# A change to a kernel

A Trainium2 kernel in raw Bass. Each change is traced through the code before it is run; then its result is given, and at the end why.

## The inputs

The reference program's inputs, by name, type and shape:

~~~text
x: float32 [4, 96, 56, 56]
L0_conv_w_qkv: float32 [144, 96]
L0_conv_w_proj: float32 [96, 48]
L0_conv_b_proj: float32 [96]
L1_conv_w_in: float32 [384, 96]
L1_conv_conv_w: float32 [192, 1, 3, 3]
L1_conv_conv_b: float32 [192]
L1_conv_x_proj_weight: float32 [8, 38, 192]
L1_conv_dt_projs_weight: float32 [8, 192, 6]
L1_conv_dt_projs_bias: float32 [8, 192]
L1_conv_A_logs: float32 [1536, 16]
L1_conv_Ds: float32 [1536]
L1_conv_ln_w: float32 [192]
L1_conv_ln_b: float32 [192]
L1_conv_w_out: float32 [96, 192]
L2_conv_w1: float32 [192, 96]
L2_conv_b1: float32 [192]
L2_conv_w2: float32 [96, 192]
L2_conv_b2: float32 [96]
L2_conv_ln_w: float32 [96]
L2_conv_ln_b: float32 [96]
L3_conv_in_proj_w: float32 [384, 96]
L3_conv_conv_w: float32 [192, 1, 3, 3]
L3_conv_conv_b: float32 [192]
L3_conv_x_proj_w: float32 [4, 38, 192]
L3_conv_dt_proj_w: float32 [4, 192, 6]
L3_conv_dt_proj_b: float32 [4, 192]
L3_conv_A_log: float32 [4, 192, 16]
L3_conv_Ds: float32 [4, 192]
L3_conv_ln_g: float32 [192]
L3_conv_ln_b: float32 [192]
L3_conv_c1_w: float32 [384, 192, 1, 1]
L3_conv_c1_b: float32 [384]
L3_conv_bn1_g: float32 [384]
L3_conv_bn1_b: float32 [384]
L3_conv_bn1_m: float32 [384]
L3_conv_bn1_v: float32 [384]
L3_conv_c2_w: float32 [384, 1, 3, 3]
L3_conv_c2_b: float32 [384]
L3_conv_bn2_g: float32 [384]
L3_conv_bn2_b: float32 [384]
L3_conv_bn2_m: float32 [384]
L3_conv_bn2_v: float32 [384]
L3_conv_c3_w: float32 [96, 384, 1, 1]
L3_conv_c3_b: float32 [96]
L3_conv_se1_w: float32 [48, 96]
L3_conv_se1_b: float32 [48]
L3_conv_se2_w: float32 [96, 48]
L3_conv_se2_b: float32 [96]
~~~

## The kernel

This version passes the check below. Parts that the changes do not touch are left out, as marked.

~~~python
from contextlib import ExitStack
import numpy as np
import concourse.bass as bass
from concourse import mybir
F32 = mybir.dt.float32
BF16 = mybir.dt.bfloat16
ALU = mybir.AluOpType
ACT = mybir.ActivationFunctionType
AX = mybir.AxisListType
H = W = 56
L = H * W
T = 448
NT = L // T
# ... lines 14 to 17 left out
        self.nc, self.D, self.names = nc, D, 0
        self.PS = ctx.enter_context(nc.psum_tensor("PS", [128, 8, 512], F32))
# ... lines 20 to 57 left out
def prologue(chip, ctx, D):
# ... lines 59 to 65 left out
    with ExitStack() as c2:
# ... lines 67 to 85 left out
        def none(e):
            pass
# ... lines 88 to 112 left out
def prep_at(n):
# ... lines 114 to 117 left out
    if at < 14:
        return ("sum", b + 1, at // 2) if at % 2 == 0 else None
# ... lines 120 to 128 left out
def ring_uses():
    n, freed = {}, {"act": 0, "dve": 0}
    def use(by, *key):
        n[key] = len(n), by, freed[by]
        freed[by] += 1
# ... lines 134 to 154 left out
def attention(chip, K, D, src, dst, scr):
    PS = chip.PS
# ... lines 157 to 159 left out
    with ExitStack() as ctx:
# ... lines 161 to 191 left out
        scaled, summed = sems("scaled"), sems("summed")
# ... lines 193 to 201 left out
        def pe(e):
# ... lines 203 to 220 left out
            def values(b, i):
                room("v", b, i)
                for j, t in enumerate(range(*V_PAIRS[i])):
# ... lines 224 to 253 left out
            def pv(m):
# ... lines 255 to 262 left out
                for i, t in enumerate(slot_tiles(pi)):
# ... lines 264 to 283 left out
            for n in range(NSTEP):
# ... lines 285 to 290 left out
                for i, t in enumerate(slot_tiles(at % 13)):
# ... lines 292 to 303 left out
                if item:
# ... lines 305 to 307 left out
                    elif what == "qk":
                        qk(b, i)
                    elif what == "v":
# ... lines 311 to 315 left out
                elif m >= 0 and m % 13 == 12:
# ... lines 317 to 320 left out
        def act(e):
# ... lines 322 to 339 left out
            def root(b):
                e.wait_ge(full, filled("root", b, 0))
                e.activation(r_, PS[0:C, bank("root", b, 0), 0:1], ACT.Sqrt,
# ... lines 343 to 365 left out
            def rows(j):
                q0 = KT[row_tiles(j)[0]][0]
                n = sum(KT[t][1] for t in row_tiles(j))
# ... lines 369 to 398 left out
            for n in range(NSTEP):
# ... lines 400 to 411 left out
                if item:
                    what, b, i = item
                    if what == "sum":
                        add_up(b, i)
                    elif what == "mean":
                        mean(b)
                    elif what == "square":
                        square(b, i)
                    elif what == "root":
                        root(b)
                    elif what == "qk":
                        high(b, i)
                    elif what == "v":
# ... lines 425 to 432 left out
        def dve(e):
# ... lines 434 to 439 left out
            def negative(j, k):
# ... lines 441 to 451 left out
                elif k == 2:
                    e.scalar_tensor_tensor(out=mr2[:, c], in0=mr[:, c], scalar=-1.0, in1=nm[:, c, 0], op0=ALU.mult,
                                           op1=ALU.subtract).then_inc(neg, 1)
                elif k == 3:
# ... lines 456 to 502 left out
        def pool(e):
# ... lines 504 to 512 left out
            def finish(g, qc):
# ... lines 514 to 518 left out
                e.tensor_tensor(o, o, rb[:, cols], ALU.mult).then_inc(scaled, 1)
                if h == 0 and qc == 0:
                    e.wait_ge(x_ld[b % 2], 16 * (b // 2 + 1))
                e.wait_ge(scaled, NT * g + qc + 1)
# ... lines 523 to 541 left out
        def sp(e):
# ... lines 543 to 550 left out
            def stack(g):
# ... lines 552 to 557 left out
                for j, (a, c) in enumerate([(0, 0), (0, 1), (1, 0), (1, 1), (0, 2), (2, 0)]):
# ... lines 559 to 561 left out
            def denominators(g):
# ... lines 563 to 572 left out
                if g:
                    e.wait_ge(scaled, NT * g)
# ... lines 575 to 624 left out
def mirrored(off, dims, ro, rd):
    back = lambda o, ds: o + sum((k - 1) * s for s, k in ds)
# ... lines 627 to 635 left out
def taps(e, acc, pad, cw, c, t, done, group):
    o = rows8(acc)
# ... lines 638 to 646 left out
class SplitTaps:
# ... lines 648 to 660 left out
    def pool(self, e, g, acc):
        for j in range(1, 9):
# ... lines 663 to 666 left out
            e.tensor_tensor(acc, self.tmp[:, (n - 1) % self.RING, :] if j == 1 else acc, self.tmp[:, n % self.RING, :],
# ... lines 668 to 674 left out
def front(chip, K, D, lay, pair, src, xc, zd, yacc, S):
    PS, pre, w = chip.PS, lay.pre, lay.width
    groups = {who: [(c, t) for c in range(3) for t in range(NT) if FRONT_TAPS[c][t] == who] for who in "DGP"}
    tiles = [("x", t, c) for c in range(3) for t in range(NT)]
    for n, (t, c) in enumerate((t, c) for t in range(NT) for c in range(3, 6)):
# ... lines 680 to 682 left out
    with ExitStack() as ctx:
# ... lines 684 to 707 left out
        def pe(e):
# ... lines 709 to 719 left out
            for n, (kind, t, c) in enumerate(tiles):
# ... lines 721 to 735 left out
        def act(e):
            def drain(n):
# ... lines 738 to 741 left out
                elif kind == "x":
# ... lines 743 to 751 left out
            def finish(who, g):
                c, t = groups[who][g]
                if who == "D":
# ... lines 755 to 760 left out
            for i in range(2):
# ... lines 762 to 765 left out
                e.activation(r, PS[0:C, 6 + i, 0:1], ACT.Sqrt, bias=K["eps5"][0:C, :]).then_inc(gn_act, 1)
# ... lines 767 to 770 left out
            for m in range(9 * len(groups["G"])):
                g, j = divmod(m, 9)
                c, t = groups["G"][g]
# ... lines 774 to 782 left out
                for who, k in where.get(m, []):
                    finish(who, k)
            for who, k in where.get("last", []):
                finish(who, k)
        def dve(e):
# ... lines 788 to 811 left out
            for g, (c, t) in enumerate(groups["D"]):
# ... lines 813 to 816 left out
        def pool(e):
# ... lines 818 to 823 left out
            for g in range(len(groups["G"])):
                if g >= 2:
                    e.wait_ge(ready, finished_after(groups, "G", g - 2))
                split.pool(e, g, pacc[:, g % 2, :])
            if lay.dup:
                e.wait_ge(ready, len(groups["D"]) + len(groups["G"]))
# ... lines 830 to 832 left out
        def sp(e):
# ... lines 834 to 841 left out
            for n, (kind, t, c) in enumerate(tiles):
# ... lines 843 to 850 left out
def finishes(groups):
    out, last = {}, 9 * len(groups["G"]) - 1
    for who, late in (("D", 6), ("G", 4)):
        for g in range(len(groups[who])):
            m = (last + 1) * (g + 1) // len(groups[who]) + late
            out.setdefault(m if m <= last else "last", []).append((who, g))
    return out
def finished_after(groups, who, g):
    where, n = finishes(groups), 0
    for m in list(range(9 * len(groups["G"]))) + ["last"]:
        for k in where.get(m, []):
            n += 1
            if k == (who, g):
                return n
NHC, NTR, NH = 3, 3, 3
def scans(chip, K, D, lay, pair, xc, yacc, bcd, S):
    PS, pre, w = chip.PS, lay.pre, lay.width
# ... lines 868 to 887 left out
    def use(q, what, c=0):
# ... lines 889 to 893 left out
    with ExitStack() as ctx:
# ... lines 895 to 945 left out
        def pe(e):
# ... lines 947 to 987 left out
            def prepare(q, r):
# ... lines 989 to 991 left out
                elif r in (first + 1, first + 2):
                    pre_delta(q, r - first - 1)
                elif r == 6 and not ratio:
                    pre_delta(q, 2)
                elif r == 9 and not ratio:
                    total(q, 0)
            def prepare_late(q, r):
                if ratio and r == 7:
                    pre_delta(q, 2)
                elif ratio and 10 <= r < 13:
                    total(q, r - 10)
                elif not ratio and r in (10, 12):
                    total(q, r // 2 - 4)
            def gather_n(g):
                q, nn = divmod(g, 16)
                for c in range(3):
# ... lines 1008 to 1011 left out
                    elif c == on_dve(g):
# ... lines 1013 to 1015 left out
            def seed(q, c):
# ... lines 1017 to 1019 left out
                for i, p in enumerate(pieces(order, jj, w)):
# ... lines 1021 to 1039 left out
        def act(e):
# ... lines 1041 to 1114 left out
            def weight(u):
# ... lines 1116 to 1120 left out
                elif u >= NW:
# ... lines 1122 to 1187 left out
        def dve(e):
# ... lines 1189 to 1206 left out
            def prepare(q, s):
                if ratio and s == 30:
                    one_less(q)
                elif s in AFTER:
# ... lines 1211 to 1234 left out
            def scan(g, c):
# ... lines 1236 to 1243 left out
                elif g == 0 and c < 2:
# ... lines 1245 to 1252 left out
                elif c >= on_dve(g) and g >= NH:
# ... lines 1254 to 1322 left out
        def pool(e):
# ... lines 1324 to 1336 left out
            def prepare(q, r):
                if ratio and 1 <= r < 4:
                    gather(q, r - 1)
                elif ratio and 11 <= r < 14:
                    inputs(q, r - 11)
            def input1(g):
# ... lines 1343 to 1347 left out
                elif g >= NTR:
# ... lines 1349 to 1386 left out
                e.dma_start(dw[:, s], D[pre + "dw"][k]).then_inc(xp_ld[s], 16)
            def put_rows(q):
                if q >= 2:
                    e.wait_ge(t_done, 16 * (q - 1))
                e.wait_ge(x_free, use(q, "proj") + 1)
                for i in range(2):
                    e.dma_start(bcd[q % 2, :, i, :], rows[32 * i:32 * i + 32, :]).then_inc(rows_out, 16)
            def spread(g):
                q, nn = divmod(g, 16)
                if nn == 0:
                    e.wait_ge(rows_out, 32 * (q + 1))
                if g >= NBS:
                    e.wait_ge(t_done, g - NBS + 1)
                    e.wait_ge(h_done, products_before(g - NBS + 1))
                    e.wait_ge(hp_done, g - NBS + 1)
                for m in range(2):
                    e.dma_start(BC[64 * m:64 * m + 64, g % NBS],
                                bcd[q % 2, 16 * m + nn:16 * m + nn + 1].broadcast_to([64, 2, T])).then_inc(bc_ld[g % NBS], 16)
            put_rows(0)
            for g in range(min(NBS - 1, NG)):
                spread(g)
            for g in range(NG):
                q, r = divmod(g, 16)
                if q % NT == 0 and r == 0 and q // NT + 1 < NK:
                    load(q // NT + 1)
                if q + 1 < NQS and r == 4:
                    put_rows(q + 1)
                if g + NBS - 1 < NG:
                    spread(g + NBS - 1)
        chip.stage(pe, act, dve, pool, sp)
        sems.zero()
class NormGate:
    def __init__(self, chip, sb, sems, K, yacc, w, zd, pair, lg, lb):
        self.PS, self.K, self.yacc, self.w = chip.PS, K, yacc, w
        self.src, self.lg, self.lb = zd[pair], lg, lb
        self.ysum, self.sqsum = sb("ysum", [128, 2, T]), sb("sqsum", [128, 2, T])
        self.sq, self.z = sb("sq", [128, 2, 3, T]), sb("z", [128, 2, 3, T])
        self.sd, self.rs = sb("sd", [112, 2, 8]), sb("rs", [112, 2, 8])
        self.wide = sb("wide", [112, 2, 4, 128])
        self.z_ld = [sems("z_ld") for _ in range(2)]
        self.summed, self.mean_mm, self.centred = sems("summed"), sems("mean_mm"), sems("centred")
        self.squared, self.sq_summed, self.var_mm = sems("squared"), sems("sq_summed"), sems("var_mm")
        self.rooted, self.inverse, self.widened = sems("rooted"), sems("inverse"), sems("widened")
        self.spread_mm, self.scaled, self.shifted, self.gated = (sems(n) for n in ("spread_mm", "scaled", "shifted", "gated"))
    def y(self, c, t):
        return view(self.yacc, c * H * self.w + 8 * t * self.w, [[self.w, 8], [1, 56]])
    def dve_sum(self, e, t):
        s = rows8(self.ysum[:, t % 2, :])
        if t >= 2:
            e.wait_ge(self.mean_mm, t - 1)
        e.tensor_tensor(s, self.y(0, t), self.y(1, t), ALU.add).then_inc(self.summed, 1)
        e.wait_ge(self.summed, 2 * t + 1)
        e.tensor_tensor(s, s, self.y(2, t), ALU.add).then_inc(self.summed, 1)
    def pe_mean(self, e, t):
        e.wait_ge(self.summed, 2 * t + 2)
        if t:
            e.wait_ge(self.centred, t)
        e.matmul(self.PS[:, 5, 0:T], self.K["blk"][:], self.ysum[:, t % 2, :], start=True, stop=True).then_inc(self.mean_mm, 1)
    def dve_centre(self, e, t):
        e.wait_ge(self.mean_mm, t + 1)
        for c in range(3):
            a = e.tensor_tensor(self.y(c, t), self.y(c, t), rows8(self.PS[:, 5, 0:T]), ALU.subtract)
        a.then_inc(self.centred, 1)
    def act_square(self, e, t):
        e.wait_ge(self.centred, t + 1)
        if t >= 2:
            e.wait_ge(self.sq_summed, 2 * (t - 1))
        for c in range(3):
            a = e.activation(rows8(self.sq[:, t % 2, c, :]), self.y(c, t), ACT.Square)
        a.then_inc(self.squared, 1)
    def pool_sum(self, e, t):
        s = self.sqsum[:, t % 2, :]
        e.wait_ge(self.squared, t + 1)
        if t >= 2:
            e.wait_ge(self.var_mm, t - 1)
        e.tensor_tensor(s, self.sq[:, t % 2, 0, :], self.sq[:, t % 2, 1, :], ALU.add).then_inc(self.sq_summed, 1)
        e.wait_ge(self.sq_summed, 2 * t + 1)
        e.tensor_tensor(s, s, self.sq[:, t % 2, 2, :], ALU.add).then_inc(self.sq_summed, 1)
    def pe_var(self, e, t):
        e.wait_ge(self.sq_summed, 2 * t + 2)
# ... lines 1467 to 1480 stand in the diff
        if t >= 2:
            e.wait_ge(self.widened, t - 1)
        e.reciprocal(self.rs[:, t % 2, :], self.sd[:, t % 2, :]).then_inc(self.inverse, 1)
    def act_widen(self, e, t):
        e.wait_ge(self.inverse, t + 1)
        if t >= 2:
            e.wait_ge(self.spread_mm, t - 1)
        e.activation(self.wide[:, t % 2].rearrange("p q (i c) -> p (q i) c", i=2),
                     self.rs[:, t % 2, :].unsqueeze(2).broadcast_to([112, 8, 64]), ACT.Copy).then_inc(self.widened, 1)
    def pe_spread(self, e, t):
        e.wait_ge(self.widened, t + 1)
        if t:
            e.wait_ge(self.scaled, t)
        for q in range(4):
            a = e.matmul(self.PS[:, 7, 112 * q:112 * q + 112], self.wide[:, t % 2, q, :], self.K["ident"][0:112, 0:112],
                         start=True, stop=True)
        a.then_inc(self.spread_mm, 1)
    def dve_scale(self, e, t):
        e.wait_ge(self.spread_mm, t + 1)
        e.wait_ge(self.centred, t + 1)
        for c in range(3):
            y = self.y(c, t)
            a = e.scalar_tensor_tensor(out=y, in0=y, scalar=self.lg[:, c:c + 1], in1=rows8(self.PS[:, 7, 0:T]),
                                       op0=ALU.mult, op1=ALU.mult)
        a.then_inc(self.scaled, 1)
    def act_shift(self, e, t):
        e.wait_ge(self.scaled, t + 1)
        for c in range(3):
            a = e.activation(self.y(c, t), self.y(c, t), ACT.Identity, bias=self.lb[:, c:c + 1])
        a.then_inc(self.shifted, 1)
    def pool_gate(self, e, t):
        e.wait_ge(self.shifted, t + 1)
        e.wait_ge(self.z_ld[t % 2], 16 * (t // 2 + 1))
        for c in range(3):
            a = e.tensor_tensor(self.y(c, t), self.y(c, t), rows8(self.z[:, t % 2, c, :]), ALU.mult)
        a.then_inc(self.gated, 1)
    def load(self, e, t):
        if t >= 2:
            e.wait_ge(self.gated, t - 1)
        e.dma_start(self.z[:, t % 2], self.src[:, :, t * T:t * T + T]).then_inc(self.z_ld[t % 2], 16)
def halves(e, wide, src, done):
    for i in range(2):
        e.dma_start(wide[64 * i:64 * i + 64, i], src[64 * i:64 * i + 64]).then_inc(done, 16)
def tail1(chip, K, D, pair, src, dst, yacc, zd):
    PS, w = chip.PS, L1.width
    with ExitStack() as ctx:
        sb = lambda n, s, d=F32: chip.sb(ctx, n, s, d)
        wo, lg, lb = sb("wo", [128, 2, 3, C]), sb("lg", [128, 3]), sb("lb", [128, 3])
        xr, yo = sb("xr", [C, 4, T]), sb("yo", [C, 4, T])
        sems = Sems(chip, ctx)
        wo_zero, w_ld, l_ld = sems("wo_zero"), sems("w_ld"), sems("l_ld")
        norm = NormGate(chip, sb, sems, K, yacc, w, zd, pair, lg, lb)
        out_mm, added = sems("out_mm"), sems("added")
        x_ld, y_out = ([sems(s) for _ in range(4)] for s in ("x_ld", "y_out"))
        def pe(e):
            def out(t, i):
                u = 2 * t + i
                if u == 0:
                    e.wait_ge(w_ld, 32)
                e.wait_ge(norm.gated, t + 1)
                if u >= 4:
                    e.wait_ge(added, u - 3)
                for c in range(3):
                    a = e.matmul(PS[0:C, u % 4, 0:T], wo[:, i, c, :], norm.y(c, t), start=(c == 0), stop=(c == 2))
                a.then_inc(out_mm, 1)
            for r in range(-1, NT + 3):
                if r + 1 < NT:
                    norm.pe_mean(e, r + 1)
                if 0 <= r < NT:
                    norm.pe_var(e, r)
                if r >= 3:
                    out(r - 3, 0)
                if 0 <= r - 1 < NT:
                    norm.pe_spread(e, r - 1)
                if r >= 3:
                    out(r - 3, 1)
        def act(e):
            for r in range(-1, NT + 2):
                if 0 <= r - 1 < NT:
                    norm.act_root(e, r - 1)
                if r == 2:
                    e.wait_ge(l_ld, 32)
                if r >= 2:
                    norm.act_shift(e, r - 2)
                if 0 <= r - 1 < NT:
                    norm.act_widen(e, r - 1)
                if r + 1 < NT:
                    norm.act_square(e, r + 1)
        def dve(e):
            def add(t, i):
                u = 2 * t + i
                s = u % 4
                e.wait_ge(out_mm, u + 1)
                e.wait_ge(x_ld[s], 16 * (u // 4 + 1))
                if u >= 4:
                    e.wait_ge(y_out[s], 16 * (u // 4))
                e.tensor_tensor(yo[:, s, :], PS[0:C, s, 0:T], xr[:, s, :], ALU.add).then_inc(added, 1)
            norm.dve_sum(e, 0)
            e.memset(wo[:], 0.0).then_inc(wo_zero, 1)
            for r in range(-1, NT + 3):
                if r + 2 < NT:
                    norm.dve_sum(e, r + 2)
                if 0 <= r - 1 < NT:
                    norm.dve_inverse(e, r - 1)
                if r + 1 < NT:
                    norm.dve_centre(e, r + 1)
                if r == 1:
                    e.wait_ge(l_ld, 32)
                if r >= 4:
                    add(r - 4, 1)
                if 0 <= r - 1 < NT:
                    norm.dve_scale(e, r - 1)
                if r >= 3:
                    add(r - 3, 0)
            add(NT - 1, 1)
        def pool(e):
            for r in range(-1, NT + 2):
                if r >= 2:
                    norm.pool_gate(e, r - 2)
                if r + 1 < NT:
                    norm.pool_sum(e, r + 1)
        def sp(e):
            def load(u):
                t, i = divmod(u, 2)
                if u >= 4:
                    e.wait_ge(added, u - 3)
                e.dma_start(xr[:, u % 4, :], src[2 * pair + i][:, t * T:t * T + T]).then_inc(x_ld[u % 4], 16)
            def store(u):
                t, i = divmod(u, 2)
                e.wait_ge(added, u + 1)
                e.dma_start(dst[2 * pair + i][:, t * T:t * T + T], yo[:, u % 4, :]).then_inc(y_out[u % 4], 16)
            e.dma_start(lg[:], D["l1lg"]).then_inc(l_ld, 16)
            e.dma_start(lb[:], D["l1lb"]).then_inc(l_ld, 16)
            for t in range(2):
                norm.load(e, t)
            e.wait_ge(wo_zero, 1)
            halves(e, wo, D["l1wo"], w_ld)
            for u in range(4):
                load(u)
            for t in range(NT):
                if t + 2 < NT:
                    norm.load(e, t + 2)
                for u in (2 * t, 2 * t + 1):
                    store(u)
                    if u + 4 < 2 * NT:
                        load(u + 4)
            for s in range(4):
                e.wait_ge(y_out[s], 16 * len(range(s, 2 * NT, 4)))
        chip.stage(pe, act, dve, pool, sp)
        sems.zero()
class Fold:
    def __init__(self, sb, sems, name, K, bias):
        self.K, self.bias = K, bias
        self.t, self.o = sb(name, [128, 4, 3]), sb(name + "o", [128, 2, 3])
        self.root, self.step = sems("root"), sems("step")
    def act(self, e):
        e.activation(self.o[:, 0], self.t[:, 3], ACT.Sqrt, bias=self.K["eps5"][:]).then_inc(self.root, 1)
    def dve(self, e):
        t, o = self.t, self.o
        e.wait_ge(self.root, 1)
        e.reciprocal(o[:, 1], o[:, 0]).then_inc(self.step, 1)
        e.wait_ge(self.step, 1)
        e.tensor_tensor(o[:, 0], o[:, 1], t[:, 0], ALU.mult).then_inc(self.step, 1)
        e.wait_ge(self.step, 2)
        e.tensor_tensor(o[:, 1], self.bias, t[:, 2], ALU.subtract).then_inc(self.step, 1)
        e.wait_ge(self.step, 3)
# ... lines 1647 to 1658 stand in the diff
    with ExitStack() as ctx:
        sb = lambda n, s, d=F32: chip.sb(ctx, n, s, d)
        lg, lb = sb("lg", [128, 3]), sb("lb", [128, 3])
        b1, b2 = sb("b1", [128, 3]), sb("b2", [128, 3])
        w1, cw, w3 = sb("w1", [128, 2, 3, 384]), sb("cw", [128, 3, 9]), sb("w3", [128, 3, C])
        diag = sb("diag", [128, 9, 128])
        c3b, s1w, s1b = sb("c3b", [C, 1]), sb("s1w", [C, 48]), sb("s1b", [48, 1])
        s2w, s2b = sb("s2w", [48, C]), sb("s2b", [C, 1])
        pad = sb("pad", [128, 3, 58, 58])
        cv = sb("cv", [128, 2, 3, T])
        acc = sb("acc", [128, 2, 3, T])
        t3, xr = sb("t3", [C, 2, L]), sb("xr", [C, L])
        sums, sm, s1, s2 = sb("sums", [C, 2, NT]), sb("sm", [C, 1]), sb("s1", [48, 1]), sb("s2", [C, 1])
        sems = Sems(chip, ctx)
        folds = [Fold(sb, sems, f"bn{i + 1}", K, b[:]) for i, b in enumerate((b1, b2))]
        bn1, bn2 = (f.o for f in folds)
        norm = NormGate(chip, sb, sems, K, yacc, w, zd, pair, lg, lb)
        split = SplitTaps(sb, sems, pad, cw)
        l_ld, w1_zero, w1_ld, w_ld, x_ld = sems("l_ld"), sems("w1_zero"), sems("w1_ld"), sems("w_ld"), sems("x_ld")
        pad_zero, diag_ready = sems("pad_zero"), sems("diag_ready")
        full, drained, tapped = sems("full"), sems("drained"), sems("tapped")
        relued, red_mm, reduced = sems("relued"), sems("red_mm"), sems("reduced")
        freed = sems("freed")
        pooled, se_dve, y_ready, y_out = (sems(s) for s in ("pooled", "se_dve", "y_ready", "y_out"))
        place = {}
        for r in range(NK + 10):
            for what in [(r - 3, c) for c in range(3)] + [(r - 5, "tap")]:
                if 0 <= what[0] < NK and (what[1] != "tap" or TAIL_TAPS[what[0]][2] == "P"):
                    place[what] = len(place)
            for i in range(2):
                if r == NT * (i + 1) + 8:
# ... lines 1690 to 1699 stand in the diff
                u = place[k, c]
                if k == 0 and c == 0:
                    e.wait_ge(w1_ld, 32)
                e.wait_ge(norm.gated, t + 1)
                if u >= 4:
                    e.wait_ge(drained, u - 3)
                for cc in range(3):
                    a = e.matmul(PS[:, u % 4, 0:T], w1[:, i, cc, 128 * c:128 * c + 128], norm.y(cc, t),
                                 start=(cc == 0), stop=(cc == 2))
                a.then_inc(full, 1)
            def tap(k):
                t = k % NT
                u = place[k, "tap"]
                e.wait_ge(diag_ready, 1)
                e.wait_ge(drained, max(u - 3, place[k + 1 if t + 1 < NT else k, 2] + 1))
                for j in range(9):
                    dy, dx = j // 3, j % 3
                    a = e.matmul(PS[:, u % 4, 0:T], diag[:, j, :], pad[:, 2, 8 * t + dy:8 * t + dy + 8, dx:dx + 56],
                                 start=(j == 0), stop=(j == 8))
                a.then_inc(full, 1)
            def reduce_(k):
                e.wait_ge(relued, k + 1)
                if k:
                    e.wait_ge(reduced, k)
                for c in range(3):
                    a = e.matmul(PS[0:C, 4, 0:T], w3[:, c, :], cv[:, k % 2, c, :], start=(c == 0), stop=(c == 2))
                a.then_inc(red_mm, 1)
            def squeeze(i):
                u = place["squeeze", i]
                e.wait_ge(pooled, i + 1)
                e.wait_ge(drained, u - 3)
                e.matmul(PS[0:48, u % 4, 0:1], s1w[:], sm[:], start=True, stop=True).then_inc(full, 1)
            def excite(i):
                u = place["excite", i]
                e.wait_ge(drained, u)
                e.matmul(PS[0:C, u % 4, 0:1], s2w[:], s1[:], start=True, stop=True).then_inc(full, 1)
            for r in range(-1, NK + 10):
                if r + 1 < NT:
                    norm.pe_mean(e, r + 1)
                if 0 <= r < NT:
                    norm.pe_var(e, r)
                if r == 2:
                    e.wait_ge(w_ld, 112)
                if 0 <= r - 3 < NK:
                    expand(r - 3, 0)
                if 0 <= r - 1 < NT:
                    norm.pe_spread(e, r - 1)
                if 0 <= r - 3 < NK:
                    expand(r - 3, 1)
                    expand(r - 3, 2)
                if 0 <= r - 5 < NK and TAIL_TAPS[r - 5][2] == "P":
                    tap(r - 5)
                if ("squeeze", r // NT - 2) in place and r % NT == 1:
                    squeeze(r // NT - 2)
                elif ("excite", r // NT - 2) in place and r % NT == 2:
                    excite(r // NT - 2)
                if 0 <= r - 6 < NK:
                    reduce_(r - 6)
        def act(e):
            def drain(k, c):
                t = k % NT
                u = place[k, c]
                if u == 0:
                    e.wait_ge(pad_zero, 1)
                    e.wait_ge(folds[0].step, 5)
                if k >= NT:
                    e.wait_ge(tapped, 9 * tap_groups("D", min(k - NT + 1, NT - 1)))
                    e.wait_ge(relued, min(k - NT + 2, NT))
                e.wait_ge(full, u + 1)
                e.activation(pad[:, c, 1 + 8 * t:9 + 8 * t, 1:57], rows8(PS[:, u % 4, 0:T]), ACT.Relu,
                             scale=bn1[:, 0, c:c + 1], bias=bn1[:, 1, c:c + 1]).then_inc(drained, 1)
            def product(k, c, j):
                if j == 0:
                    t = k % NT
                    e.wait_ge(drained, place[k + 1 if t + 1 < NT else k, c] + 1)
                split.act(e, c, k % NT, tap_group("G", k, c), j)
            def relu(k, c):
                v = k % 2
                if k >= 2:
                    e.wait_ge(red_mm, k - 1)
                who, x = TAIL_TAPS[k][c], total_at(k, c)
                if who == "P":
                    u = place[k, "tap"]
                    e.wait_ge(full, u + 1)
                    x = PS[:, u % 4, 0:T]
                elif who == "D":
                    e.wait_ge(tapped, 9 * (tap_group("D", k, c) + 1))
                else:
                    e.wait_ge(split.used, split.done(tap_group("G", k, c)))
                a = e.activation(cv[:, v, c, :], x, ACT.Relu, scale=bn2[:, 0, c:c + 1],
# ... lines 1790 to 1796 stand in the diff
                i, t = divmod(k, NT)
                e.wait_ge(red_mm, k + 1)
                e.activation(t3[:, i, t * T:t * T + T], PS[0:C, 4, 0:T], ACT.Identity, bias=c3b[:],
                             accum_out=sums[:, i, t:t + 1]).then_inc(reduced, 1)
            def squeeze(i):
                u = place["squeeze", i]
                e.wait_ge(full, u + 1)
                e.activation(s1[:], PS[0:48, u % 4, 0:1], ACT.Relu, bias=s1b[:], scale=1.0 / L).then_inc(drained, 1)
            def excite(i):
                u = place["excite", i]
                e.wait_ge(full, u + 1)
                if i:
                    e.wait_ge(y_ready, 2 * i)
                e.activation(s2[:], PS[0:C, u % 4, 0:1], ACT.Sigmoid, bias=s2b[:]).then_inc(drained, 1)
            for r in range(-1, NK + 11):
                if 0 <= r - 1 < NT:
                    norm.act_root(e, r - 1)
                if 0 <= r - 2 < NT:
                    norm.act_shift(e, r - 2)
                if 0 <= r - 1 < NT:
                    norm.act_widen(e, r - 1)
                if r + 1 < NT:
                    norm.act_square(e, r + 1)
                if r == -1:
                    e.wait_ge(l_ld, 96)
                    for f in folds:
                        f.act(e)
                if r == 2:
                    e.wait_ge(w_ld, 112)
                if r == 6:
                    e.wait_ge(folds[1].step, 5)
                if 0 <= r - 7 < NK:
                    keep(r - 7)
                mine = TAIL_TAPS[r - 5].find("G") if 0 <= r - 5 < NK else -1
                for n in range(3):
                    if 0 <= r - 6 < NK:
                        a = relu(r - 6, sorted(range(3), key=lambda c: "PDG".index(TAIL_TAPS[r - 6][c]))[n])
                        if n == 2:
                            a.then_inc(relued, 1)
                    if n == 0 and ("squeeze", r // NT - 2) in place and r % NT == 2:
                        squeeze(r // NT - 2)
                    elif n == 0 and ("excite", r // NT - 2) in place and r % NT == 3:
                        excite(r // NT - 2)
                    for j in range(3):
                        if mine >= 0:
                            product(r - 5, mine, 3 * n + j)
                        if j == 1 and 0 <= r - 3 < NK:
                            drain(r - 3, n)
        def dve(e):
            def tap(k, c):
# ... lines 1847 to 1856 stand in the diff
                e.reduce_sum(sm[:], sums[:, i, :], axis=AX.X).then_inc(pooled, 1)
            def final(i):
                e.wait_ge(drained, place["excite", i] + 1)
                e.tensor_scalar(s2[:], s2[:], 1.0, None, ALU.add).then_inc(se_dve, 1)
                e.wait_ge(se_dve, i + 1)
                e.wait_ge(x_ld, 16 * (i + 1))
                for h in range(2):
                    cols = slice(h * L // 2, h * L // 2 + L // 2)
                    e.scalar_tensor_tensor(out=xr[:, cols], in0=t3[:, i, cols], scalar=s2[:], in1=xr[:, cols],
                                           op0=ALU.mult, op1=ALU.add).then_inc(y_ready, 1)
            norm.dve_sum(e, 0)
            e.memset(w1[:], 0.0).then_inc(w1_zero, 1)
            for r in range(-1, NK + 5):
                if r + 2 < NT:
                    norm.dve_sum(e, r + 2)
                if 0 <= r - 1 < NT:
                    norm.dve_inverse(e, r - 1)
                if r + 1 < NT:
                    norm.dve_centre(e, r + 1)
                if r == 0:
                    e.wait_ge(l_ld, 96)
                    for f in folds:
                        f.dve(e)
                if r == 2:
                    e.wait_ge(w_ld, 112)
                if r == NT + 7:
                    total(0)
                mine = [c for c in range(3) if TAIL_TAPS[r - 5][c] == "D"] if 0 <= r - 5 < NK else []
                for c in mine[:1]:
                    tap(r - 5, c)
                if 0 <= r - 1 < NT:
                    norm.dve_scale(e, r - 1)
                for c in mine[1:]:
                    tap(r - 5, c)
                if r == NT + 10:
                    final(0)
            total(1)
            final(1)
        def pool(e):
            for r in range(-1, NK + 5):
                if 0 <= r - 2 < NT:
                    norm.pool_gate(e, r - 2)
                if r + 1 < NT:
                    norm.pool_sum(e, r + 1)
                if r == 0:
                    edges(e, pad, pad_zero)
                    e.wait_ge(w_ld, 112)
                    for k in range(9):
                        a = e.tensor_scalar(diag[:, k, :], K["ident"][:], cw[:, 2, k:k + 1], None, ALU.mult)
                    a.then_inc(diag_ready, 1)
                k = r - 5
                if 0 <= k < NK and "G" in TAIL_TAPS[k]:
                    c = TAIL_TAPS[k].index("G")
                    if k >= 2:
                        e.wait_ge(relued, k - 1)
                    split.pool(e, tap_group("G", k, c), acc[:, k % 2, c, :])
        def sp(e):
            for t, k in ((lg, "l3lg"), (lb, "l3lb"), (b1, "c1b"), (b2, "c2b"), (folds[0].t, "bn1"), (folds[1].t, "bn2")):
                e.dma_start(t[:], D[k]).then_inc(l_ld, 16)
            for t in range(2):
                norm.load(e, t)
            for t, k in ((cw, "c2w"), (w3, "c3w"), (c3b, "c3b"), (s1w, "s1w"), (s1b, "s1b"), (s2w, "s2w"), (s2b, "s2b")):
                e.dma_start(t[:], D[k]).then_inc(w_ld, 16)
            e.wait_ge(w1_zero, 1)
            halves(e, w1, D["c1w"], w1_ld)
            for t in range(2, NT):
                norm.load(e, t)
            for i in range(2):
                if i:
                    e.wait_ge(y_out, 32 * i)
                e.dma_start(xr[:], src[2 * pair + i]).then_inc(x_ld, 16)
                for h in range(2):
                    cols = slice(h * L // 2, h * L // 2 + L // 2)
                    e.wait_ge(y_ready, 2 * i + h + 1)
                    e.dma_start(dst[2 * pair + i][:, cols], xr[:, cols]).then_inc(y_out, 16)
            e.wait_ge(y_out, 64)
        chip.stage(pe, act, dve, pool, sp)
        sems.zero()
def ssm(chip, K, D, lay, src, dst, zd, bcd):
    w = lay.width
# ... lines 1937 to 1980 left out
def local(chip, K, D, src, dst, scr):
    PS = chip.PS
# ... lines 1983 to 1991 left out
    with ExitStack() as ctx:
# ... lines 1993 to 2003 left out
        S, R, E = sb("S", [112, 2, 616]), sb("R", [112, 2, 616]), sb("E", [112, 2, 616])
# ... lines 2005 to 2022 left out
        summed, divided, scaled, chosen = sems("summed"), sems("divided"), sems("scaled"), sems("chosen")
# ... lines 2024 to 2043 left out
        def pe(e):
            def before(b, what):
# ... lines 2046 to 2057 left out
                elif name == "var":
                    e.wait_ge(gn_act, b + 1)
                    e.matmul(PS[0:C, P, 0:1], K["gn"][:], v_, start=True, stop=True).then_inc(full(name), 1)
                elif name == "centre":
# ... lines 2062 to 2064 left out
                elif name == "stat":
# ... lines 2066 to 2093 left out
            def turn(n):
                b, i, j = tile(n)
                e.wait_ge(scaled, n + 1)
# ... lines 2097 to 2100 left out
                for h, blocks in enumerate(key_blocks(i, j)):
                    for k, (_, off, kn) in enumerate(blocks):
# ... lines 2103 to 2105 left out
            def gather(n):
# ... lines 2107 to 2113 left out
                blocks = [(k, q, kn) for k, (q, _, kn) in enumerate(first)] + \
                         [(4 + k, q, kn) for k, (q, _, kn) in enumerate(rest)]
                for u, (k, q, kn) in enumerate(blocks):
# ... lines 2117 to 2119 left out
            def hidden(g, h):
# ... lines 2121 to 2125 left out
                elif g:
# ... lines 2127 to 2163 left out
        def act(e):
            def before(b, what):
# ... lines 2166 to 2175 left out
                if name == "var":
                    e.activation(r_, PS[0:C, P, 0:1], ACT.Sqrt, bias=K["eps5"][0:C, :]).then_inc(free(name), 1)
                elif name == "centre":
# ... lines 2179 to 2184 left out
                elif name == "stat":
# ... lines 2186 to 2190 left out
                    else:
                        e.activation(rows[:, c % 2, :], PS[0:2, P, 0:T], ACT.Sqrt, bias=clamp[:, 0:1]).then_inc(free(name), 1)
# ... lines 2193 to 2199 left out
            def roots(b):
                e.wait_ge(st_ld, 32 * b)
                e.activation(st[:, 0, :], st[:, 0, :], ACT.Sqrt, bias=K["eps5"][0:112, :]).then_inc(rooted, 1)
                e.activation(st[:, 1, :], st[:, 1, :], ACT.Sqrt).then_inc(rooted, 1)
# ... lines 2204 to 2215 left out
            def keep(n):
# ... lines 2217 to 2222 left out
                for h, blocks in enumerate((first, rest)):
# ... lines 2224 to 2257 left out
        def dve(e):
# ... lines 2259 to 2306 left out
            def divide(n):
                s = n % 2
                e.wait_ge(summed, n + 1)
                if n >= 2:
                    e.wait_ge(scaled, n - 1)
# ... lines 2312 to 2318 left out
            def scale(n):
# ... lines 2320 to 2322 left out
                e.tensor_scalar(E[:, s, 0:nk], E[:, s, 0:nk], den[:, s, 1:2], None, ALU.mult).then_inc(scaled, 1)
# ... lines 2324 to 2507 left out
def program(nc, D, x, out, stages=(0, 1, 2, 3)):
    with ExitStack() as ctx:
# ... lines 2510 to 2513 left out
        zd = nc.dram_tensor("zscratch", (2, 128, 3, L), F32, kind="Internal").ap()
# ... lines 2515 to 2518 left out
        for i, s in enumerate(stages):
# ... lines 2520 to 2522 left out
            elif s == 1:
                ssm(chip, K, D, L1, a, b, zd, bcd)
            elif s == 2:
# ... lines 2526 to 2611 left out
    D = {n: nc.dram_tensor(f"in_{n}", a.shape, F32, kind="ExternalInput").ap() for n, a in arrays.items()}
# ... lines 2613 to 2622 left out
~~~

## The check

Each version is built for the chip and then run in the instruction-level simulator with its race detector on. The run must end, and the outputs must be finite and agree with the reference within bounds. A version can fail by a data race, a semaphore race, a deadlock, NaN or inf, wrong values, a read of memory that it has not written, or a refusal by the build. The simulator fills memory that was never written with NaN and refuses most reads of bytes that still belong to an earlier tile.

## Change 1, to the kernel above

~~~diff
--- before.py
+++ after.py
@@ -1467,14 +1467,14 @@
         if t:
             e.wait_ge(self.rooted, t)
         for q in range(4):
-            a = e.matmul(self.PS[0:112, 6, 2 * q:2 * q + 2], self.sqsum[:, t % 2, 112 * q:112 * q + 112],
+            a = e.matmul(self.PS[0:112, 7, T + 2 * q:T + 2 * q + 2], self.sqsum[:, t % 2, 112 * q:112 * q + 112],
                          self.K["blk"][:, 0:128:64], start=True, stop=True)
         a.then_inc(self.var_mm, 1)
     def act_root(self, e, t):
         e.wait_ge(self.var_mm, t + 1)
         if t >= 2:
             e.wait_ge(self.inverse, t - 1)
-        e.activation(self.sd[:, t % 2, :], self.PS[0:112, 6, 0:8], ACT.Sqrt,
+        e.activation(self.sd[:, t % 2, :], self.PS[0:112, 7, T:T + 8], ACT.Sqrt,
                      bias=self.K["eps5"][0:112, :]).then_inc(self.rooted, 1)
     def dve_inverse(self, e, t):
         e.wait_ge(self.rooted, t + 1)
@@ -1647,12 +1647,17 @@
         e.tensor_tensor(o[:, 1], o[:, 1], o[:, 0], ALU.mult).then_inc(self.step, 1)
         e.wait_ge(self.step, 4)
         e.tensor_tensor(o[:, 1], o[:, 1], t[:, 1], ALU.add).then_inc(self.step, 1)
-FREE = 4
-TAIL_TAPS = ("DDP", "DDG", "DDP", "DDG", "DDG", "DGP", "DDG", "DDG", "DGP", "DDG", "DDG", "DDG", "DDG", "DGP")
+IN_SBUF = 2
+TAIL_TAPS = ("DGP", "DDG", "DDP", "DDG", "DGP", "DDG", "DDG", "DGP", "DDG", "DDG", "DGP", "DDG", "DDG", "DDP")
 def tap_group(who, k, c):
     return sum(t.count(who) for t in TAIL_TAPS[:k]) + TAIL_TAPS[k][:c].count(who)
 def tap_groups(who, k):
     return sum(t.count(who) for t in TAIL_TAPS[:k + 1])
+D_GROUPS = [(k, c) for k, t in enumerate(TAIL_TAPS) for c in range(3) if t[c] == "D"]
+def relued_last(k, c):
+    return "G" not in TAIL_TAPS[k] and c == TAIL_TAPS[k].rfind("D")
+def freed_after(d):
+    return sum(not relued_last(k, c) for k, c in D_GROUPS[:d + 1])
 def tail3(chip, K, D, pair, src, dst, yacc, zd):
     PS, w = chip.PS, L3.width
     NK = 2 * NT
@@ -1690,10 +1695,9 @@
                     place["squeeze", i] = len(place)
                 elif r == NT * (i + 1) + 9:
                     place["excite", i] = len(place)
-        NSB = tap_groups("D", FREE - 1)
         def total_at(k, c):
             d = tap_group("D", k, c)
-            return PS[:, 5 + (d - NSB) % 3, 0:T] if TAIL_TAPS[k][c] == "D" and k >= FREE else acc[:, k % 2, c, :]
+            return PS[:, 5 + d % 3, 0:T] if TAIL_TAPS[k][c] == "D" and d != IN_SBUF else acc[:, k % 2, c, :]
         def pe(e):
             def expand(k, c):
                 i, t = divmod(k, NT)
@@ -1790,7 +1794,7 @@
                                  bias=bn2[:, 1, c:c + 1])
                 if who == "P":
                     a.then_inc(drained, 1)
-                elif who == "D" and k >= FREE:
+                elif who == "D" and not relued_last(k, c):
                     a.then_inc(freed, 1)
                 return a
             def keep(k):
@@ -1847,10 +1851,10 @@
                 t = k % NT
                 e.wait_ge(drained, place[k + 1 if t + 1 < NT else k, c] + 1)
                 d = tap_group("D", k, c)
-                if k < FREE and k >= 2:
-                    e.wait_ge(relued, k - 1)
-                elif d >= NSB + 3:
-                    e.wait_ge(freed, d - NSB - 2)
+                if d >= 3 and relued_last(*D_GROUPS[d - 3]):
+                    e.wait_ge(relued, D_GROUPS[d - 3][0] + 1)
+                elif d >= 3:
+                    e.wait_ge(freed, freed_after(d - 3))
                 taps(e, total_at(k, c), pad, cw, c, t, tapped, d)
             def total(i):
                 e.wait_ge(reduced, NT * (i + 1))
~~~

### Trace

1. Hunks in order.
 - `pe_var`: the output moves from bank 6, columns 0..7, to `PS[0:112, 7, T + 2q ...]`, which is bank 7, columns 448..455.
 - `act_root`: reads those columns.
 - Constants: `FREE` goes and `IN_SBUF = 2` comes. `TAIL_TAPS` is changed. `D_GROUPS`, `relued_last` and `freed_after` are new.
 - `total_at`: every D group except d = 2 goes to bank 5 + d % 3; d = 2 goes to `acc`.
 - `relu`: `freed` rises for each D relu except `relued_last`.
 - DVE `tap`: waits on `relued` or `freed` for group d - 3.

2. Shape and legality of the moved variance. T = 448, so the columns end at 456 of 512 fp32, inside bank 7's 2 KiB. `pe_spread` writes `PS[:, 7, 112q:112q+112]`, columns 0..447, so the bytes are disjoint. Each matmul has `start=True, stop=True`. Clearing written-bits over the bank leaves data alone, and nothing accumulates across instructions there. Values survive on that account.

3. D group table: k0: 0; k1: 1,2; k2: 3,4; k3: 5,6; k4: 7; k5: 8,9; k6: 10,11; k7: 12; k8: 13,14; k9: 15,16; k10: 17; k11: 18,19; k12: 20,21; k13: 22,23. That is 24 groups. `relued_last` holds for (2,1), d = 4, and (13,1), d = 23. The relu order is P, D, G, so with no G the last D is n == 2 and carries `relued`. Every other D carries `freed` alone. One increment each; the two schemes match.

4. Counts. d = 3 waits `freed_after(0)` = 1, the relu of d = 0. d = 4 waits 2. d = 5 waits 3. d = 7 has predecessor d = 4, so it waits `relued` 3, the end of k = 2. d = 8 has predecessor 5: `freed_after(5)` = 5 (0,1,2,3,5), which is correct. d = 23 has predecessor 20: 21 entries less d = 4 gives 20. Bank reuse is covered.

5. Do early taps meet the norm in banks 5 and 6? DVE runs tap(k) at r = k + 5. At r = 5, `dve_centre(6)`, the last reader of bank 5, is issued before `tap(0, 0)` on the same queue, and `pe_mean(6)` was waited through `mean_mm`. Bank 6 no longer has a norm user, so d = 1 at r = 6 is free. d = 2 would have hit bank 7 between scale(5) and scale(6); it goes to `acc[:, 1, 1, :]`. That slot's next writer is the Pool group at k = 7, behind `relued` 6. d = 5 enters bank 7 at r = 8, after `dve_scale(6)`, which follows root(6), widen(6) and spread(6) by semaphores.

6. Could the new waits deadlock? At DVE r = 7, d = 4 waits the relu of d = 1, ACT r = 7. Before it ACT needs `var_mm` 7 (PE r = 6), `scaled` 6 (DVE r = 6), `inverse` 7 (DVE r = 7, earlier than the taps) and `red_mm` 1 (PE r = 6). All come earlier. PE expand(4, 0) has u = 13 and needs `drained` 10: u = 9 is tap(0), drained by ACT at r = 6. No cycle appears.

7. Does the drain order still follow `place`? P sits at k = 0,2,4,7,10,13. A tap placed after expand(r-3) is drained at ACT r + 1, n = 0, before drain(·, 0). At r = 15 the order is (12,c), tap 10, squeeze; at ACT r = 16 the P relu comes first, then `squeeze`, then drains. Orders agree. P is always c = 2, matching `diag` built from `cw[:, 2, ...]`.

8. G at k = 0 is new. Pool r = 5 issues gate(3) and sum(6) first; ACT square(6) at r = 5 precedes the products. The slot `acc[:, 0, 1, :]` has no earlier user. The body of `SplitTaps` is left out, but the group count stays 12.

9. Back to bank 7, now used by three engines within `NormGate`. What orders `pe_spread(r-1)` against `act_root(r)`? PE at step r issues `pe_var(r)` and then, soon after, `pe_spread(r-1)`. The spread waits `widened` r and `scaled` r-1. `act_root(r)` waits `var_mm` r + 1 and `inverse` r - 1. With r = 1 in `tail1`: spread(0) waits `widened` 1; root(1) waits `var_mm` 2. ACT issues widen(0), square(2), root(1). Spread(0) does not wait `rooted` 2, and root(1) does not wait `spread_mm` 1 (only t >= 2 has an `inverse` wait, and root has no spread wait at all). The pair is unordered: PE writes bank 7, partitions 0..127, while ACT reads bank 7, partitions 0..111.

10. Is the overlap real in time? var(1) waits `sq_summed` 4, from two slow Pool additions, and `rooted` 1. Its last matmul raises `var_mm` to 2, which releases root(1), and spread(0) is the next PE instruction with `widened` 1 likely already reached. They may start together.

11. Other pairs. `dve_scale(0)` waits `spread_mm` 1 and `centred` 1 and reads bank 7; root(1) reads the same bank with nothing between them. For `pe_var(2)`: it waits `sq_summed` 6 and `rooted` 2. Those need centre(2), DVE step 1, but scale(0) is issued after centre(2) in the same step. pe_mean(3) before it needs `summed` 8 and `centred` 3, both also before scale(0). So PE may write columns 448..455 while DVE reads 0..447. A middle trip, t = 4 against scale(2), has the same shape.

12. Does the disjointness of columns save it? The Trainium skill's PSUM page says a collision is by bank × 32-partition quadrant, that disjoint columns of one bank still collide, and that reads against reads count too. Quadrants 0..3 are all shared. Before the change, variance had bank 6 to itself and its `rooted` wait sufficed; that wait does not cover bank 7's other users.

13. Weighing. The tap bookkeeping, counts and ring order hold. The bank 7 sharing is unordered in `tail1`, the first stage to run `NormGate`, and again in `tail3`. Values by byte would be right, so if the detector compared bytes only, the version would pass; the check names PSUM bank conflicts. The forecast is a race report on bank 7 between `pe_spread` or `dve_scale` and the variance accesses.

Verdict before the run: it fails with a data race (chance of passing: 23 in 100).

### Result

The version failed with a data race.

~~~text
PsumBankConflict: PSUM bank conflict (core 0): Activation READ(PS) and the earlier PE WRITE(PS) both use PSUM bank 7, partitions 0-31, and nothing orders them: the earlier instruction is PE instruction #10969 and engine Activation is only synchronized with PE instructions through #10965.
Prior Instruction I-80237 :  PE Matmult out=[dt.float32@PS_set+3920:[[4096, 128], [1, 112]]] in=[dt.float32@ident_1_set:[[128, 112], [1, 112]], dt.float32@wide_183_set+384:[[1024, 112], [1, 128]]] start_tensor_calc=True stop_tensor_calc=True tile_size=(128, 128) tile_position=(0, 0)  update:S[spread_mm_195]++1
Current Instruction I-80403 : ACT Activation wait:S[var_mm_191]>=2 out=[dt.float32@sd_181_set+8:[[16, 112], [1, 8]]] in=[dt.float32@PS_set+4032:[[4096, 112], [1, 8]], dt.float32@eps5_10_set:[[1, 112], [1, 1]], 1, 0] func=ActivationFunctionType.Sqrt  update:S[rooted_192]++1
~~~

## Trying a fix

Step 9 found it: Activation I-80403 is `act_root(1)`, released by `var_mm` 2, and PE I-80237, raising `spread_mm`, is a `pe_spread(0)` matmul, both in bank 7. Bank 4 avoids step 11's pairs too; `tail3`'s `reduce_(0)` shares it and must follow the last root.

~~~diff
--- before.py
+++ after.py
@@ -1468,5 +1468,5 @@
             e.wait_ge(self.rooted, t)
         for q in range(4):
-            a = e.matmul(self.PS[0:112, 7, T + 2 * q:T + 2 * q + 2], self.sqsum[:, t % 2, 112 * q:112 * q + 112],
+            a = e.matmul(self.PS[0:112, 4, 2 * q:2 * q + 2], self.sqsum[:, t % 2, 112 * q:112 * q + 112],
                          self.K["blk"][:, 0:128:64], start=True, stop=True)
         a.then_inc(self.var_mm, 1)
@@ -1475,5 +1475,5 @@
         if t >= 2:
             e.wait_ge(self.inverse, t - 1)
-        e.activation(self.sd[:, t % 2, :], self.PS[0:112, 7, T:T + 8], ACT.Sqrt,
+        e.activation(self.sd[:, t % 2, :], self.PS[0:112, 4, 0:8], ACT.Sqrt,
                      bias=self.K["eps5"][0:112, :]).then_inc(self.rooted, 1)
     def dve_inverse(self, e, t):
@@ -1726,4 +1726,6 @@
                 if k:
                     e.wait_ge(reduced, k)
+                else:
+                    e.wait_ge(norm.rooted, NT)
                 for c in range(3):
                     a = e.matmul(PS[0:C, 4, 0:T], w3[:, c, :], cv[:, k % 2, c, :], start=(c == 0), stop=(c == 2))
~~~

Variance leaves bank 7 and keeps bank 6 free for the D ring. In `tail3`, `rooted` 7 orders `act_root(6)` before `reduce_(0)`. That root opens ACT r = 7 and needs `var_mm` 7, issued earlier at PE r = 6, and `inverse` 5, so no cycle appears; `keep(0)` comes later. The `rooted` wait inside `pe_var` covers the other trips. The remaining risk is a fault in the new D ring, which no run has reached yet. Chance of passing: 85 in 100.

The patched version failed with a data race.

~~~text
RaceCondition: Single-core race (core 0)
WRITE(PS) without proper synchronization with prior op READ(PS) which is DVE instruction #15555, but this WRITE is only synchronized with DVE instructions through #15548.
Prior Instruction I-183706 : DVE TensorTensor out=[dt.float32@yacc_419_set+8960:[[9408, 128], [1, 448]]] in=[dt.float32@yacc_419_set+8960:[[9408, 128], [1, 448]], dt.float32@PS_set+2560:[[4096, 128], [1, 448]]] op=AluOpType.subtract  update:S[centred_548]++1
[cut]
~~~

### A second try, on top of the first

The bank 7 fault is gone; this one was hidden behind it. Prior I-183706, DVE #15555, reads `PS` +2560, bank 5, for `yacc` +8960: likely c = 2, t = 6 of `tail3`'s `dve_centre(6)`. The writer is cut, but only `tap(0, 0)` fits: the new `total_at` puts d = 0 in bank 5 instead of `acc`. Step 5 trusted queue order. The tap waits `drained` from ACT r = 4, where `act_square(5)` saw `centred` 6; three scales, one inverse and three subtractions follow, making 15548 + 7 = 15555. A wait for `centred` NT before d = 0 supplies the order. Bank 6 has no norm user. For d = 5 in bank 7, `dve_scale(6)` precedes d = 4's taps, whose chained `tapped` waits, in left-out lines, likely cover it.

~~~diff
--- before.py
+++ after.py
@@ -1854,5 +1854,7 @@
                 e.wait_ge(drained, place[k + 1 if t + 1 < NT else k, c] + 1)
                 d = tap_group("D", k, c)
-                if d >= 3 and relued_last(*D_GROUPS[d - 3]):
+                if d == 0:
+                    e.wait_ge(norm.centred, NT)
+                elif d >= 3 and relued_last(*D_GROUPS[d - 3]):
                     e.wait_ge(relued, D_GROUPS[d - 3][0] + 1)
                 elif d >= 3:
~~~

`centred` rises once per t, so NT = 7 is its full count, raised by the last subtraction of `dve_centre(6)`, issued before `tap(0, 0)` at r = 5. The wait therefore covers the read of bank 5 and cannot deadlock. Groups from d = 3 keep their waits. What remains is the d = 5 entry into bank 7, which rests on the left-out body of `taps`, and later ring reuse, recounted but not yet run. Chance of passing: 88 in 100.

The patched version passed the check.

The pass confirms that no reported fault remains; the patched version was not run on a chip. The patch cures both faults and keeps bank 6 free for D totals from d = 1. It gives up the overlap of `reduce_(0)` with `act_root(6)` and of `tap(0, 0)` with `dve_centre(6)`. The second try's account of d = 5 guessed at the left-out `taps`; the pass agrees with it but does not show that body.

## Why change 1 failed

The Trainium skill's PSUM page decides the first fault: collisions go by bank × 32-partition quadrant, so disjoint columns do not help. Before the change, `rooted` and `var_mm` sufficed because bank 6 had no other user while the norm ran.

A chip would be harmed when the two overlap: the page gives status 1004 and wrong read data (not run).

The second rule is the check's: a write over bytes that an earlier instruction of the same engine, here the Vector engine, read needs a wait or an explicit drain too. Before, d = 0 went to `acc`. The writer's line is cut from the message, so `tap(0, 0)` is inferred; the pass with the one added wait bears it out. Harm on a chip from that pair is not shown.

The trace in hindsight. The forecast of a race was right. Step 9 decided it and named the very pair, spread(0) against root(1); step 12 supplied the bank rule.

Step 5 is false where it takes "on the same queue" as enough for the entry of d = 0 into bank 5, and step 13's "ring order hold" falls with it. The first failure hid this. Step 13 is also false in "if the detector compared bytes only, the version would pass": the second message reports a write over the bytes of bank 5 that `dve_centre(6)` reads, and change 1 already held that pair.

Step 12 is false in "variance had bank 6 to itself": in `tail3` the earlier kernel also put D totals there through `PS[:, 5 + (d - NSB) % 3, 0:T]`, with NSB = 8, from k = 4 (DVE r = 9), after the norm had ended.

Step 13's "the first stage to run `NormGate`" rests on left-out lines; the message names no stage. Its "the check names PSUM bank conflicts" is false: the printed check lists a data race and a semaphore race but no bank conflict, and the message shows that the detector works by bank. Step 8 calls the `SplitTaps` body left out; a few of its lines are printed, and the rest is unseen.

The scale(0) pairs of step 11 are not in a message; the patched version lacks them, since variance left bank 7. The first failure did not test the counts of steps 3, 4 and 6. The patched version ran with them unchanged and passed.

To carry over. When a small PSUM result is moved into spare columns of a bank in use, list every engine that touches that bank and quadrant and find a wait, direct or through a chain, between the accesses of each two engines, since disjoint columns still collide. A matmul's semaphore count does not cover the matmuls issued after it. When a new writer takes over bytes of a bank, find a wait, direct or through a chain, for their last reader as well; even where both are on the Vector engine's queue, the check asks for a wait or an explicit drain.
